# A change to a kernel

A Trainium2 kernel in Tile. Each change is traced through the code before it is run; then its result is given, and at the end why.

## The inputs

The reference program's inputs, by name, type and shape:

~~~text
L0_attn_x: float32 [2, 2048, 256]
L0_attn_qkv_w: float32 [256, 768]
L0_attn_qkv_b: float32 [768]
L0_attn_out_w: float32 [256, 256]
L0_attn_out_b: float32 [256]
L0_ffn_g1: float32 [256]
L0_ffn_be1: float32 [256]
L0_ffn_mix_w: float32 [256, 256]
L0_ffn_mix_b: float32 [256]
L0_ffn_g2: float32 [256]
L0_ffn_be2: float32 [256]
L0_ffn_router_w: float32 [256, 8]
L0_ffn_w1: float32 [8, 256, 1024]
L0_ffn_b1: float32 [8, 1024]
L0_ffn_w2: float32 [8, 1024, 256]
L0_ffn_b2: float32 [8, 256]
~~~

## The kernel

This version passes the check below. Parts that the changes do not touch are left out, as marked.

~~~python
from contextlib import ExitStack
from heapq import heappop, heappush
import concourse.bass as bass
import concourse.tile as tile
from concourse import mybir
from concourse._compat import with_exitstack
from concourse.masks import make_identity
F32 = mybir.dt.float32
F32R = mybir.dt.float32r
I32 = mybir.dt.int32
AF = mybir.ActivationFunctionType
ALU = mybir.AluOpType
AX = mybir.AxisListType
PSUM = bass.MemoryType.PSUM
P = 128
B, S, D = 2, 2048, 256
H, HD = 16, 16
G = 4
F, E = 1024, 8
NTB = B * S // 512
TPB = S // 512
NFC = F // P
EPS = 1e-5
TILE = 256
NEARLY = -(-(2 * (B * S - 512) - E * (TILE - 1)) // TILE)
NWHOLE = -(-(2 * B * S - E * (TILE - 1)) // TILE)
NHALF = (2 * B * S + E * (P - 1)) // P - 2 * NWHOLE
NTILE = NWHOLE + NHALF
NAFTER = 1
ROOM = B * S + TILE
LIST = E * ROOM + (E - 1) * TILE
BIG = 3.0e38
HIGH = -4096
ROW_BV, ROW_OB, ROW_G1, ROW_BE1, ROW_MB = range(5)
COL_BQK, COL_BSW, COL_G2, COL_BE2, COL_B1 = 0, 8, 16, 18, 20
N_COLS = COL_B1 + E * NFC
CST_COS, CST_SIN, CST_ONE, CST_SEL, CST_REV = 0, 8, 16, 24, 28
N_CST = CST_REV + E
# ... lines 39 to 55 left out
):
# ... lines 57 to 60 left out
    cp = ctx.enter_context(tc.tile_pool(name="cp", bufs=1))
    ident = cp.tile([P, P], F32, name="ident")
    make_identity(nc, ident)
    wide_rows = cp.tile([P, 2, D], F32, name="wide_rows")
    rows_sb = cp.tile([P, 5, 2], F32, name="rows_sb")
    cols_sb = cp.tile([P, N_COLS], F32, name="cols_sb")
    cst_sb = cp.tile([P, N_CST], F32, name="cst_sb")
    tri = cp.tile([P, P], F32, name="tri")
    ones = cp.tile([P, P], F32, name="ones")
    order_i = cp.tile([P, NTILE], I32, name="order_i")
    order = cp.tile([P, NTILE], F32, name="order")
    after = cp.tile([P, E, NAFTER], F32, name="after")
    base = cp.tile([P, E], F32, name="base")
    tok = cp.tile([P, NTB * 4], I32, name="tok")
    seen = cp.tile([P, E], F32, name="seen")
    lp = ctx.enter_context(tc.tile_pool(name="lists", bufs=1, space=bass.MemoryType.DRAM))
    x_list = lp.tile([LIST, D + 2], F32, name="x_list")
    acc = lp.tile([B * S + P, D], F32, name="acc")
    accv = acc[0 : B * S].rearrange("(n i p) d -> n p i d", p=P, i=4)
    none = cp.tile([P, D + 2], F32, name="none")
    none_i = cp.tile([P, 1], I32, name="none_i")
    filled: list = []
    placed: list = []
    def wait_for(ins, others):
        for other in others:
            tc.add_manual_dep(
                ins,
                other.name,
                mybir.DependencyInfo(mybir.DependencyClass.Sync, mybir.DependencyReason.DATA),
                reason="rows of the lists",
            )
    def op_mul(eng, out, a, k, op, b):
        if eng is nc.vector:
            eng.scalar_tensor_tensor(out, a, k, b, op, ALU.mult)
        else:
            t = cp.tile(list(a.shape), F32, name="op_mul", tag=f"op_mul{a.shape[1:]}")
            eng.tensor_single_scalar(t, a, k, op)
            eng.tensor_mul(out, t, b)
    def rsqrt(r, v, q, eng):
        nc.vector.tensor_single_scalar(
            q.bitcast(I32), v.bitcast(I32), 1, ALU.logical_shift_right
        )
        nc.vector.tensor_scalar(
            r.bitcast(I32), q.bitcast(I32), -1.0, float(0x5F3759DF), ALU.mult, ALU.add
        )
        nc.vector.tensor_scalar_mul(v, v, -0.5)
        for _ in range(3):
            eng.tensor_mul(q, r, r)
            eng.tensor_mul(q, q, v)
            op_mul(eng, r, q, 1.5, ALU.add, r)
    bp = ctx.enter_context(tc.tile_pool(name="chain", bufs=1))
    ps_mx = ctx.enter_context(tc.tile_pool(name="ps_mx", bufs=3, space=PSUM))
    with ExitStack() as actx:
        ep = actx.enter_context(tc.tile_pool(name="early", bufs=1))
        ap_ = actx.enter_context(tc.tile_pool(name="attn", bufs=1))
        dp = actx.enter_context(tc.tile_pool(name="stacks", bufs=1, space=bass.MemoryType.DRAM))
        ps_sc = actx.enter_context(tc.tile_pool(name="ps_sc", bufs=4, space=PSUM))
        ps_av = actx.enter_context(tc.tile_pool(name="ps_av", bufs=1, space=PSUM))
        wqk = ep.tile([P, 2, 2, H, HD], F32, name="wqk")
        wv = ep.tile([P, 2, H, HD], F32, name="wv")
        ow = bp.tile([P, 2, D], F32, name="ow")
        mixw = bp.tile([P, 2, D], F32, name="mixw")
        rw = bp.tile([P, 2, E], F32, name="rw")
        bqk = ep.tile([P, 2, 2], F32, name="bqk")
        vt: list = []
        def make_values():
            pool = ap_ if vt else ep
            t = pool.tile([P, 16, 17 * H + 16], F32, name=f"vt{len(vt)}")
            nc.gpsimd.memset(t[:, :, 17 * H :], 0.0)
            nc.gpsimd.memset(
                t[:, :, 0 : 17 * H].rearrange("p k (h c) -> p k h c", c=17)[:, :, :, HD:], 1.0
            )
            vt.append(t)
        mt = [ap_.tile([P, 4, P], F32, name=f"mt{i}", tag=f"mt{i}") for i in range(2)]
        sel = [ap_.tile([P, P], F32R, name=f"sel{i}", tag=f"sel{i}") for i in range(2)]
        x_in: dict = {}
        def load_x(b, tb):
            n = b * TPB + tb
            pool, tag, bufs = (ap_, f"km{tb % 2}", 3) if b == 0 else (ep, "x_in", 1)
            x_in[b, tb] = pool.tile([P, 4, D], F32, name=f"x_in_{n}", tag=tag, bufs=bufs)
            return nc.sync.dma_start(out=x_in[b, tb], in_=xv[n]).ins
        ET = mybir.EngineType
        IN_ORDER = {ET.PE, ET.Activation, ET.DVE, ET.SP}
        with tc.tile_pool(name="wraw", bufs=1) as wp, tc.manual_schedule(engines=IN_ORDER):
            wr = bp.tile([P, 2, H, 3, HD], F32, name="wr", tag="zx", bufs=1)
            cs = wp.tile([P, 2, H, 8], F32, name="cs")
            nc.sync.dma_start(out=cst_sb, in_=cst)
            nc.scalar.dma_start(
                out=cs.rearrange("p a h d -> p (a h d)"), in_=rope.partition_broadcast(P)
            )
            load_x(0, 0)
            nc.scalar.dma_start(
                out=wr.rearrange("p c h t d -> p c (h t d)"),
                in_=qkv_w.rearrange("(c p) n -> p c n", p=P),
            )
            nc.sync.dma_start(out=cols_sb, in_=cols)
            def rotate(eng, s):
                ins = []
                for c in range(2):
                    u1, u2 = wr[:, c, :, s, 0:8], wr[:, c, :, s, 8:16]
                    for dst, a, b_, op in (
                        (wqk[:, c, s, :, 0:8], u1, u2, ALU.subtract),
                        (wqk[:, c, s, :, 8:16], u2, u1, ALU.add),
                    ):
                        t1 = wp.tile([P, H, 8], F32, name="t1", tag=f"t1_{s}", bufs=2)
                        t2 = wp.tile([P, H, 8], F32, name="t2", tag=f"t2_{s}", bufs=2)
                        ins.append(eng.tensor_mul(t1, a, cs[:, 0]).ins)
                        eng.tensor_mul(t2, b_, cs[:, 1])
                        eng.tensor_tensor(dst, t1, t2, op)
                return ins
            for i in range(2):
                nc.gpsimd.memset(mt[i], 0.0)
            dense = bp.tile([P, 4, HD], F32, name="dense", tag="comb", bufs=1)
            nc.vector.tensor_copy(dense, ident.rearrange("p (j r) -> p j r", r=32)[:, :, 0:HD])
            dense = dense.rearrange("p j d -> p (j d)")
            rotate(nc.gpsimd, 1)
            make_values()
            nc.gpsimd.memset(none, 0.0)
            nc.gpsimd.iota(none_i, pattern=[[0, 1]], base=B * S, channel_multiplier=1)
# ... lines 180 to 194 left out
            after_i = bp.tile([P, E, NAFTER], I32, name="after_i", tag="after_i", bufs=1)
            nc.gpsimd.iota(after_i, pattern=[[ROOM, E], [P, NAFTER]], base=0, channel_multiplier=1)
            nc.gpsimd.tensor_copy(after, after_i)
            nc.gpsimd.iota(tok, pattern=[[P, NTB * 4]], base=0, channel_multiplier=1)
            nc.gpsimd.memset(seen, 0.0)
            turned_ = rotate(nc.vector, 0)
            for tb in range(1, TPB):
                wait_for(load_x(0, tb), turned_[:1])
            t3 = bp.tile([P, 2, G], F32, name="t3", tag="rest", bufs=1)
            t4 = bp.tile([P, 2, G], F32, name="t4", tag="both", bufs=1)
            for s in range(2):
                nc.vector.tensor_mul(
                    t3[:, s],
                    cols_sb[:, COL_BQK + 4 * s : COL_BQK + 4 * s + 4],
                    cst_sb[:, CST_COS : CST_COS + 4],
                )
                nc.vector.tensor_mul(
                    t4[:, s],
                    cols_sb[:, COL_BSW + 4 * s : COL_BSW + 4 * s + 4],
                    cst_sb[:, CST_SIN : CST_SIN + 4],
                )
            nc.vector.tensor_add(t3, t3, t4)
        def make_sel():
            for p in range(2):
                t5 = ap_.tile([P, 1], F32, name="t5", tag="t5", bufs=2)
                nc.vector.tensor_add(
                    t5, ident[:, 2 * p : 2 * p + 1], ident[:, 2 * p + 1 : 2 * p + 2]
                )
                for at in (64 + 2 * p, 65 + 2 * p):
                    nc.vector.tensor_add(t5, t5, ident[:, at : at + 1])
                nc.vector.tensor_copy(sel[p], t5.to_broadcast([P, P]))
        def dense_bias():
            ps = ps_sc.tile([P, 4], F32, name="ps_bqk", tag="sc")
            for gl in range(2):
                nc.tensor.matmul(
                    ps[64 * gl : 64 * gl + 64, :],
                    lhsT=dense,
                    rhs=t3.rearrange("p s (hh gl) -> p gl (s hh)", gl=2)[:, gl],
                    start=True,
                    stop=True,
                )
            nc.vector.tensor_copy(bqk.rearrange("p s hh -> p (s hh)"), ps)
        visits = [(b, qb, g) for b in range(B) for qb in range(TPB) for g in range(G)]
        NSTEP = len(visits) * 16
        AHEAD = 18
        now = [0]
        todo: list = [[], []]
        count = [0]
        def later(steps, fn, cost=0.0, urgent=False):
            count[0] += 1
            heappush(todo[0 if urgent else 1], (now[0] + steps, count[0], cost, fn))
        def work(budget):
            for heap in todo:
                while heap and heap[0][0] <= now[0] and budget > 0:
                    _, _, cost, fn = heappop(heap)
                    fn()
                    budget -= cost
        held: set = set()
        def holding(name, fn, *args):
            if name in held:
                later(1, lambda: holding(name, fn, *args))
            else:
                held.add(name)
                fn(*args)
        leading = [True]
        def bank(name, *shape):
            if leading[0]:
                return ps_sc.tile([P, *shape], F32, name=name, tag="sc")
            return ps_mx.tile([P, *shape], F32, name=name, tag="mx")
        xT: dict = {}
        stores: list = []
        stack: dict = {}
        km: dict = {}
        qm: dict = {}
        mrow: dict = {}
        def prep_x(b, tb, c):
            if c == 0:
                xT[b, tb] = ep.tile([P, 2, 512], F32, name=f"xT_{b}_{tb}", tag="xT", bufs=4)
            ps = bank("ps_x", 512)
            for i in range(4):
                nc.tensor.transpose(
                    ps[:, i * P : (i + 1) * P], x_in[b, tb][:, i, c * P : (c + 1) * P], ident
                )
            nc.scalar.copy(xT[b, tb][:, c, :], ps)
        def qk_parts(b, tb, s, hh):
            first = leading[0]
            at_once = first and hh == 0 and (s == 1 or tb == 0)
            full, hi = (
                ap_.tile([P, 512], F32, name=k, tag="ex", bufs=8)
                if first and hh == 0 and s == 1
                else ep.tile([P, 512], F32, name=k, tag=k, bufs=2)
                for k in ("full", "hi")
            )
            ps = bank("ps_qk", 512)
            def product(c):
                nc.tensor.matmul(
                    ps,
                    lhsT=wqk[:, c, s, 8 * hh : 8 * hh + 8, :].rearrange("p h d -> p (h d)"),
                    rhs=xT[b, tb][:, c, :],
                    start=(c == 0),
                    stop=(c == 1),
                )
                if c == 1:
                    nc.scalar.activation(full, ps, AF.Identity, bias=bqk[:, s, hh : hh + 1])
            def split():
                nc.vector.tensor_single_scalar(
                    hi.bitcast(I32), full.bitcast(I32), HIGH, ALU.bitwise_and
                )
                lo = full
                (nc.vector if at_once else nc.gpsimd).tensor_sub(lo, full, hi)
                name = f"st_{b}_{tb}_{s}_{hh}"
                t = dp.tile([8, HD, 4, 512], F32, name=name, tag=name)
                stack[b, tb, s, hh] = t
                parts = (hi, lo, hi, lo) if s == 0 else (hi, hi, lo, lo)
                for pair in range(2 if at_once else 0):
                    to = km[0][pair][:, tb * 512 : (tb + 1) * 512] if s else qm[0][pair]
                    to = to.bitcast(F32).rearrange("(h d r) s -> r (h d) s", d=HD, r=4)
                    for r, part in enumerate(parts):
                        (nc.sync, nc.gpsimd)[r % 2].dma_start(
                            out=to[r], in_=part[32 * pair : 32 * pair + 32, :]
                        )
                def store():
                    for r, part in enumerate(parts):
                        (nc.sync if first else nc.gpsimd).dma_start(
                            out=t[:, :, r].rearrange("h d s -> (h d) s"), in_=part
                        )
                if at_once:
                    stores.append(store)
                else:
                    store()
            return lambda: product(0), lambda: product(1), split
        def prep_qk(b, tb, s, hh):
            first, second, split = qk_parts(b, tb, s, hh)
            first()
            second()
            if leading[0]:
                split()
            else:
                later(1, split)
        def prep_v(b, kt, n=2):
            ps = bank("ps_v", n, D)
            for i in range(n):
                k = kt % 4 + i
                for c in range(2):
                    nc.tensor.matmul(
                        ps[:, i, :],
                        lhsT=xT[b, kt // 4][:, c, k * P : (k + 1) * P],
                        rhs=wv[:, c].rearrange("p h d -> p (h d)"),
                        start=(c == 0),
                        stop=(c == 1),
                    )
            nc.scalar.copy(
                vt[b][:, kt : kt + n, 0 : 17 * H].rearrange("p k (h c) -> p k h c", c=17)[
                    :, :, :, 0:HD
                ],
                ps.rearrange("p k (h d) -> p k h d", d=HD),
            )
        def load_stack(dst, b, tb, s, g, pair):
            at = 4 * (g % 2) + 2 * pair
            nc.sync.dma_start(
                out=dst.bitcast(F32),
                in_=stack[b, tb, s, g // 2][at : at + 2].rearrange("h d r s -> (h d r) s"),
            )
        def load_k(w):
            b, _, g = visits[w]
            km[w] = [
                ap_.tile([P, S], F32R, name=f"km_{w}_{pair}", tag=f"km{pair}", bufs=3)
                for pair in range(2)
            ]
            for tb in range(TPB if w else 0):
                for pair in range(2):
                    load_stack(km[w][pair][:, tb * 512 : (tb + 1) * 512], b, tb, 1, g, pair)
        def load_q(w):
            b, qb, g = visits[w]
            qm[w] = []
            for pair in range(2):
                t = ap_.tile([P, 512], F32R, name=f"qm_{w}_{pair}", tag=f"qm{pair}", bufs=3)
                qm[w].append(t)
                if w:
                    load_stack(t, b, qb, 0, g, pair)
        pm: dict = {}
        def maxima(t, half):
            w, kt = divmod(t, 16)
            i = 2 * kt + half
            qt, kb, pair = i // 8, (i // 2) % 4, i % 2
            if w == 0:
                qt, kb = kb, qt
            if i == 0:
                pm[w] = ap_.tile([P, 4, 4, 4], F32, name=f"pm_{w}", tag="pm", bufs=2)
            ps = [ps_mx.tile([P, 512], F32, name="ps_mx", tag="mx") for _ in range(2)]
            for j in range(2):
                r = slice(64 * j, 64 * j + 64)
                nc.tensor.matmul(
                    ps[j],
                    lhsT=qm[w][pair][r, qt * P : (qt + 1) * P],
# ... lines 390 to 399 left out
        def maxima_done(w):
            m = mt[w % 2]
            nm = ap_.tile([P, 4, 4], F32, name="nm", tag="nm", bufs=2)
            nc.vector.tensor_reduce(nm, pm.pop(w), AX.X, ALU.max, negate=True)
            def part(t, low):
                return t.rearrange("p i (j k l) -> p i k j l", j=2, l=2)[:, :, 0:2, :, low]
            nmv = nm.rearrange("p i (k j) -> p i k j", j=2)
# ... lines 407 to 410 left out
            def rows_of():
                ps = bank("ps_m", 512)
                for i in range(4):
                    nc.tensor.transpose(ps[:, i * P : (i + 1) * P], m[:, i, :], ident)
                t = ap_.tile([P, 512], F32R, name=f"mrow_{w}", tag="mrow", bufs=2)
                nc.scalar.copy(t, ps)
                mrow[w] = t
            later(2, rows_of, 0.5, urgent=True)
        def scores(w, kt, pair):
            sc = [ps_sc.tile([P, 512], F32, name="ps_sc", tag="sc") for _ in range(2)]
            for j in range(2):
                r = slice(64 * j, 64 * j + 64)
                nc.tensor.matmul(
                    sc[j],
                    lhsT=km[w][pair][r, kt * P : (kt + 1) * P],
                    rhs=qm[w][pair][r, :],
                    start=True,
                    stop=False,
                )
            for j in range(2):
                r = slice(64 * j, 64 * j + 64)
                nc.tensor.matmul(
                    sc[j], lhsT=sel[pair][r, :], rhs=mrow[w][r, :], start=False, stop=True
                )
            out = []
            for j in range(2):
                ex = ap_.tile([P, 512], F32, name="ex", tag="ex", bufs=8)
                nc.scalar.activation(ex, sc[j], AF.Exp, scale=0.25)
                out.append(ex)
            return out
        av_of: dict = {}
        otok: dict = {}
        def values(w, kt, exs):
            b, _, g = visits[w]
            if kt == 0:
                av_of[w] = ps_av.tile([P, 512], F32, name=f"av_{w}", tag="av")
            av = av_of[w]
            for h in range(4):
                at = 17 * (4 * g + h)
                nc.tensor.matmul(
                    av[32 * h : 32 * h + 32, :],
                    lhsT=vt[b][:, kt, at : at + 32],
                    rhs=exs[h],
                    start=(kt == 0),
                    stop=(kt == 15),
                )
            if kt == 15:
                attn_out(w)
        def attn_out(w):
            b, qb, g = visits[w]
            av = av_of.pop(w)
            avs = bp.tile([P, 512], F32, name="avs", tag="avs", bufs=2)
            nc.scalar.copy(avs, av)
            if g == 0:
                otok[b, qb] = bp.tile([P, 4, D], F32, name=f"otok_{b}_{qb}", tag="otok", bufs=1)
            def divide():
# ... lines 467 to 470 left out
                rd = bp.tile([P, 4, 4], F32, name="rd", tag="rd", bufs=2)
# ... lines 472 to 484 left out
            later(1, divide, 0.5, urgent=True)
        def turned(src, dst, c, scale, bias, name):
            ps = bank(name, 512)
            for i in range(4):
                nc.tensor.transpose(ps[:, i * P : (i + 1) * P], src(i, c), ident)
            if scale is None:
                nc.scalar.activation(dst[:, c, :], ps, AF.Identity, bias=bias(c))
            else:
                nc.scalar.activation(dst[:, c, :], ps, AF.Identity, bias=bias(c), scale=scale(c))
        def small(name, *shape):
            return bp.tile([P, *shape], F32, name=name, tag=name, bufs=1)
        def two_products(name, turned_in, w, k, sum_, mv):
# ... lines 497 to 508 left out
            def moments(i):
                st = bp.tile([P, 6], F32, name="st", tag="st", bufs=3)
                nc.vector.bn_stats(st, sum_[:, i, :])
                nc.vector.bn_aggr(mv[:, i, :], st)
# ... lines 513 to 515 left out
        def residual(b, qb):
            n = b * TPB + qb
            xres[n] = bp.tile([P, 4, D], F32, name=f"xr_{n}", tag="xr", bufs=2)
            nc.sync.dma_start(out=xres[n], in_=xv[n])
            nc.gpsimd.tensor_add(
                xres[n], xres[n], wide_rows[:, 0:1, :].to_broadcast([P, 4, D])
            )
        def block(b, qb):
# ... lines 524 to 527 left out
            oT = bp.tile([P, 2, 512], F32, name=f"oT_{n}", tag="fT", bufs=1)
# ... lines 529 to 542 left out
            def project(k):
                two_products("ps_p", oT, ow, k, xr, mv)
                if k == 1:
                    later(3, lambda: norms(n, xr, mv, eng, pitch, gap))
            for k in range(2):
                later(3 + 2 * pitch * k, lambda k=k: project(k), 2.0)
        def norms(n, xr, mv, eng, pitch, gap):
            z = bp.tile([P, 4, D], F32, name=f"z_{n}", tag="zx", bufs=1)
            x2 = bp.tile([P, 4, D], F32, name=f"x2_{n}", tag="x2", bufs=1)
            nT = bp.tile([P, 2, 512], F32, name=f"nT_{n}", tag="fT", bufs=1)
            mv2 = small("mv2", 4, 2)
            def normalize():
# ... lines 555 to 563 left out
                def scaled(i):
                    nc.scalar.activation(
                        z[:, i, :],
                        xr[:, i, :],
                        AF.Identity,
                        bias=nb[:, i : i + 1],
                        scale=r2[:, i : i + 1],
                    )
                def rest():
                    for i in range(4):
                        first(i)
                    nc.gpsimd.tensor_add(x2, xr, wide_rows[:, 1:2, :].to_broadcast([P, 4, D]))
                def first(i):
                    eng.tensor_scalar(
                        xr[:, i, :],
                        xr[:, i, :],
                        mv[:, i, 0:1],
                        r1[:, i : i + 1],
                        ALU.subtract,
                        ALU.mult,
                    )
# ... lines 585 to 602 left out
            def mix(k):
                two_products("ps_mix", nT, mixw, k, x2, mv2)
                if k == 1:
                    later(3, lambda: lists(n, xr, x2, mv2, eng, gap))
            normalize()
        def lists(n, xr, x2, mv, eng, gap):
            zx = bp.tile([P, 2, 4, D + 2], F32, name=f"zx_{n}", tag="zx", bufs=1)
            n2T = bp.tile([P, 2, 512], F32, name=f"n2T_{n}", tag="fT", bufs=1)
# ... lines 611 to 615 left out
                def scaled(i):
                    nc.scalar.activation(
                        zx[:, 0, i, 0:D],
                        x2[:, i, :],
                        AF.Identity,
                        bias=nb[:, i : i + 1],
                        scale=r[:, i : i + 1],
                    )
                def rest():
                    nc.gpsimd.tensor_add(xr, xr, x2)
                    nc.gpsimd.tensor_copy(zx[:, 0, :, D].bitcast(I32), tok[:, 4 * n : 4 * n + 4])
                    nc.gpsimd.tensor_copy(zx[:, 1, :, 0 : D + 1], zx[:, 0, :, 0 : D + 1])
# ... lines 628 to 664 left out
            def done():
                queue = nc.gpsimd if n == NTB - 1 else nc.sync
                queue.dma_start(out=accv[n], in_=xr)
                held.discard("chain")
            make_rows()
        def choose(lg, comb, n, zx, eng, then):
            NH = 4
            rev = cst_sb[:, CST_REV : CST_REV + E].unsqueeze(1).to_broadcast([P, NH, E])
            def wide(t):
                return t.unsqueeze(2).to_broadcast([P, NH, E])
            def first_max(src, one, tag):
                m, k = small(f"m{tag}", NH), small(f"k{tag}", NH)
                nc.vector.tensor_reduce(m, src, AX.X, ALU.max)
                nc.vector.tensor_tensor(one, src, wide(m), ALU.is_equal)
                nc.vector.tensor_mul(one, one, rev)
                nc.vector.tensor_reduce(k, one, AX.X, ALU.max)
                nc.vector.tensor_tensor(one, one, wide(k), ALU.is_equal)
                return m
            def over_experts(dst, src):
                if eng is nc.vector:
                    nc.vector.tensor_reduce(dst, src, AX.X, ALU.add)
                    return
                half = small("half", NH, E // 2)
                eng.tensor_add(half, src[:, :, 0:4], src[:, :, 4:8])
                eng.tensor_add(half[:, :, 0:2], half[:, :, 0:2], half[:, :, 2:4])
                eng.tensor_add(dst, half[:, :, 0], half[:, :, 1])
            one = [small(f"one{k}", NH, E) for k in range(2)]
            rest, both = small("rest", NH, E), small("both", NH, E)
            top = first_max(lg, one[0], "1")
            def second():
                nc.vector.scalar_tensor_tensor(rest, one[0], -BIG, lg, ALU.mult, ALU.add)
                first_max(rest, one[1], "2")
                eng.tensor_add(both, one[0], one[1])
                nc.vector.tensor_sub(rest, lg, wide(top))
                nc.scalar.activation(rest, rest, AF.Exp)
                later(1 if eng is nc.vector else 2, places, 0.3)
            def places():
# ... lines 702 to 723 left out
                at_i = bp.tile([P, 2, NH], I32, name="at_i", tag="at_i", bufs=2)
# ... lines 725 to 749 left out
        def fill_after():
            at = bp.tile([P, E, NAFTER], F32, name="places_after", tag="after", bufs=1)
            at_i = bp.tile([P, E, NAFTER], I32, name="after_i", tag="after_i", bufs=1)
            nc.gpsimd.tensor_add(at, after, seen.unsqueeze(2).to_broadcast([P, E, NAFTER]))
            nc.gpsimd.tensor_copy(at_i, at)
            def fill(e):
                for k in range(NAFTER):
                    ins = nc.gpsimd.indirect_dma_start(
                        out=x_list,
                        out_offset=bass.IndirectOffsetOnAxis(ap=at_i[:, e, k : k + 1], axis=0),
                        in_=none,
                        in_offset=None,
                    ).ins
                    tc.declare_no_dep(ins, group="lists", reason="after the rows of all tokens")
                    tc.add_to_no_dep_group("lists", ins)
                    wait_for(ins, recent[-1:])
                    filled.append(ins)
            for e in range(E):
# ... lines 768 to 770 left out
        taken = cp.tile([1, E + 1], F32, name="taken")
        def tile_list(n, size, short, last_list):
# ... lines 773 to 775 left out
            work_ = bp.tile([1, 1024], F32, name="tiles", tag="fT", bufs=1)
            def row(*shape):
                k, at = 1, room[0]
                for d in shape:
                    k *= d
                room[0] += k
                t = work_[:, at : at + k]
                return t if len(shape) == 1 else t.rearrange("p (a b) -> p a b", b=shape[1])
# ... lines 784 to 813 left out
            nc.vector.tensor_scalar(
                d, tiles, -1.0, float(ROOM // size), ALU.mult, ALU.add
            )
            which, start = row(n), row(n)
            if others:
                nc.vector.tensor_add(d, d, taken[:, 1:])
                nc.vector.tensor_sub(d, d, taken[:, 0:E])
            nc.vector.tensor_reduce(which, past, AX.X, ALU.add)
            nc.vector.tensor_mul(past, past, d.unsqueeze(1).to_broadcast([1, n, E]))
            nc.vector.tensor_reduce(start, past, AX.X, ALU.add)
            nc.vector.tensor_add(start, start, order[0:1, 0:n])
            if others:
                nc.vector.tensor_scalar_add(start, start, taken[:, 0:1])
            nc.vector.tensor_scalar_min(which, which, float(E - 1))
            k = len(lists_of)
            which_i = cp.tile([1, n], I32, name=f"which_{k}")
            start_i = cp.tile([1, n], I32, name=f"start_{k}")
            nc.vector.tensor_copy(which_i, which)
            nc.vector.tensor_copy(start_i, start)
            lists_of.append((which_i, start_i))
            if not last_list:
                nc.vector.tensor_sub(cnt, tiles, last)
                nc.vector.tensor_scalar(cnt, cnt, float(n), 0.0, ALU.add, ALU.max)
                nc.vector.tensor_tensor(cnt, cnt, tiles, ALU.min)
                if not others:
                    nc.vector.memset(taken, 0.0)
                nc.vector.tensor_add(taken[:, 0:E], taken[:, 0:E], cnt)
        def early_tiles():
            tile_list(NEARLY, TILE, TILE - 1, False)
        def other_tiles():
            tile_list(NWHOLE - NEARLY, TILE, TILE - 1, False)
            nc.vector.tensor_scalar_mul(taken, taken, float(TILE // P))
            tile_list(NHALF, P, 0, True)
        def no_tokens():
            ins = nc.sync.dma_start(
                out=x_list[E * ROOM :].rearrange("(a p) w -> p a w", p=P),
                in_=none.unsqueeze(1).to_broadcast([P, (LIST - E * ROOM) // P, D + 2]),
            )
            filled.append(ins.ins)
        def load_rest():
            for j, k in enumerate((ROW_OB, ROW_MB)):
                nc.sync.dma_start(
                    out=wide_rows[:, j, :], in_=rows[k * D : (k + 1) * D].partition_broadcast(P)
                )
            with nc.allow_non_contiguous_dma(reason="small vectors to columns"):
                nc.sync.dma_start(out=rows_sb, in_=rows_col)
            nc.sync.dma_start(out=ow, in_=out_w.rearrange("(c p) n -> p c n", p=P))
            nc.sync.dma_start(out=mixw, in_=mix_w.rearrange("(c p) n -> p c n", p=P))
            nc.sync.dma_start(out=rw, in_=router_w.rearrange("(c p) e -> p c e", p=P))
            for c in range(2):
                at = slice(c * P, (c + 1) * P)
                nc.gpsimd.tensor_add(mixw[:, c, at], mixw[:, c, at], ident)
        def small_steps(at, items):
            for fn, cost, *args in items:
                later(at, lambda fn=fn, args=args: fn(*args), cost)
                at += 2 if cost > 1 else 1
        def qk_items(b, tb, which):
            return [(prep_qk, 2.0, b, tb, s, hh) for s, hh in which]
        def v_items(b, tb):
            return [(prep_v, 2.0, b, kt) for kt in range(4 * tb, 4 * tb + 4, 2)]
        make_values()
        with tc.manual_schedule(engines=IN_ORDER):
            load_q(0)
            load_k(0)
            for tb in range(TPB - 1):
                for c in range(2):
                    prep_x(0, tb, c)
                if tb == 0:
                    first, second, split = qk_parts(0, 0, 0, 0)
                    first()
                    dense_bias()
                    second()
                    split()
                prep_qk(0, tb, 1, 0)
                if tb == 0:
                    for c in range(2):
                        nc.scalar.copy(wv[:, c], wr[:, c, :, 2, :])
            make_sel()
            late_q = [(TPB - 2, 1), (TPB - 1, 0), (TPB - 1, 1)]
            pieces: list = [("x", TPB - 1, c) for c in range(2)] + [("qk", TPB - 1, 1, 0)]
            more = [("qk", tb, 1, 1) for tb in range(TPB)]
            more += [("qk", tb, 0, hh) for tb in range(TPB) for hh in range(2) if (tb, hh) not in late_q][1:]
            for kt in range(16):
                if kt % 2 == 0:
                    pieces.append(more.pop(0))
                pieces.append(("v", kt))
            assert not more
            soon: list = []
            def piece():
                for item in list(soon):
                    item[0] -= 1
                    if item[0] <= 0:
                        soon.remove(item)
                        item[1]()
                if not pieces:
                    return
                item = pieces[0]
                if item[0] == "qk":
                    _, *which = pieces.pop(0)
                    first, second, split = qk_parts(0, *which)
                    pieces.insert(0, ("fn", second, split))
                    first()
                elif item[0] == "fn":
                    _, second, split = pieces.pop(0)
                    second()
                    soon.append([2, split])
                elif item[0] == "x":
                    prep_x(0, *pieces.pop(0)[1:])
                else:
                    prep_v(0, pieces.pop(0)[1], 1)
            now[0] = 0
            for k, (tb, hh) in enumerate(late_q):
                small_steps(12 + 2 * k, qk_items(0, tb, ((0, hh),)))
            for tb, at in enumerate((38, 52, 104, 168)):
                later(at - 6, lambda tb=tb: load_x(1, tb))
                small_steps(at, [(prep_x, 0.5, 1, tb, c) for c in range(2)])
                small_steps(
                    at + 3,
                    qk_items(1, tb, ((1, 0), (1, 1), (0, 0), (0, 1))) + v_items(1, tb),
                )
            for w in range(2, len(visits)):
                later(16 * w - AHEAD - 10, lambda w=w: load_k(w))
                later(16 * w - AHEAD - 6, lambda w=w: load_q(w))
            later(8, load_rest)
            later(36, lambda: nc.sync.dma_start(out=acc[B * S :], in_=none[:, 0:D]))
            later(37, no_tokens)
            def max_step(t, half):
                if t < NSTEP:
                    maxima(t, half)
            for t in range(AHEAD):
                now[0] = t - AHEAD
                if t == 8:
                    load_q(1)
                    load_k(1)
                elif 2 <= t < 7:
                    stores.pop(0)()
                for half in range(2):
                    max_step(t, half)
                    piece()
                work(1.0)
            assert not pieces and not soon and not stores
            leading[0] = False
            before = None
            for t in range(NSTEP):
                now[0] = t
                w, kt = divmod(t, 16)
                exs = scores(w, kt, 0) + scores(w, kt, 1)
                max_step(t + AHEAD, 0)
                work(1.0)
                if before is not None:
                    values(*before)
                max_step(t + AHEAD, 1)
                before = (w, kt, exs)
            values(*before)
            now[0] = NSTEP
    wtp = ctx.enter_context(tc.tile_pool(name="weights", bufs=1))
    kp = ctx.enter_context(tc.tile_pool(name="ffn", bufs=1))
    ps_h = ctx.enter_context(tc.tile_pool(name="ps_h", bufs=2, space=PSUM))
    ps_y = ctx.enter_context(tc.tile_pool(name="ps_y", bufs=2, space=PSUM))
    ps_t = ctx.enter_context(tc.tile_pool(name="ps_t", bufs=1, space=PSUM))
    x_tiles = [x_list.rearrange("(t s p) w -> t p s w", p=P, s=k) for k in (1, 2)]
    w1v = w1.rearrange("e (c p) f -> e p c f", p=P)
    w2v = w2.rearrange("e (k p) d -> e p k d", p=P)
    b1v = cols[:, COL_B1:].rearrange("p (e k) -> e p k", e=E)
    first_tile = (0, NEARLY, NWHOLE)
    def load_tile(t):
        k = sum(t >= first for first in first_tile) - 1
        which_i, start_i = lists_of[k]
        i = t - first_tile[k]
        ns = 1 if t >= NWHOLE else TILE // P
        e = nc.sync.value_load(which_i[0:1, i : i + 1], min_val=0, max_val=E - 1)
        at = nc.sync.value_load(
            start_i[0:1, i : i + 1], min_val=0, max_val=LIST // (ns * P) - 1
        )
        pool, bufs = (wtp, 2) if t < 2 else (kp, 4)
        b1 = kp.tile([P, NFC], F32, name=f"b1_{t}", tag="b1", bufs=5) if t >= 2 else wtp.tile(
            [P, NFC], F32, name=f"b1_{t}", tag="b1", bufs=2
        )
        w1t = pool.tile([P, 2, F], F32, name=f"w1_{t}", tag="w1", bufs=bufs)
        w2t = pool.tile([P, NFC, D], F32, name=f"w2_{t}", tag="w2", bufs=bufs)
        xg = wtp.tile([P, ns, D + 2], F32, name=f"xg_{t}", tag="xg", bufs=6)
        ins = nc.sync.dma_start(
            out=xg, in_=x_tiles[ns - 1][bass.ds(at, 1)].rearrange("a p s w -> (a p) s w")
        ).ins
        if t == NEARLY:
            assert len(filled) > E * NAFTER
        if t in (0, NEARLY):
            wait_for(ins, filled + placed)
        elif t < NEARLY:
            tc.declare_no_dep(ins, group="lists", reason="rows of full tiles of earlier blocks")
            tc.add_to_no_dep_group("lists", ins)
        nc.sync.dma_start(out=b1, in_=b1v[bass.ds(e, 1)].rearrange("a p k -> (a p) k"))
        nc.sync.dma_start(out=w1t, in_=w1v[bass.ds(e, 1)].rearrange("a p c f -> (a p) c f"))
        nc.sync.dma_start(out=w2t, in_=w2v[bass.ds(e, 1)].rearrange("a p k d -> (a p) k d"))
        def load_b2():
            b2t = kp.tile([P, D], F32, name=f"b2_{t}", tag="b2", bufs=6)
            nc.sync.dma_start(out=b2t, in_=b2[bass.ds(e, 1)].to_broadcast([P, D]))
            return b2t
        return xg, b1, w1t, w2t, load_b2 if t < 2 else load_b2()
    def turn_tile(t, xg):
        ns = xg.shape[1]
        xT = wtp.tile([P, 2, ns * P], F32, name=f"xT_{t}", tag="xgT", bufs=2)
        ps = ps_t.tile([P, 2, ns * P], F32, name="ps_x", tag="t")
        for c in range(2):
            for s in range(ns):
                nc.tensor.transpose(
                    ps[:, c, s * P : (s + 1) * P], xg[:, s, c * P : (c + 1) * P], ident
                )
        for c in range(2):
            nc.vector.tensor_scalar(
                xT[:, c, :],
                ps[:, c, :],
                cols_sb[:, COL_G2 + c : COL_G2 + c + 1],
                cols_sb[:, COL_BE2 + c : COL_BE2 + c + 1],
                ALU.mult,
# ... lines 1029 to 1031 left out
    def between():
        now[0] += 1
        work(1.0)
    def hidden(t, xT, b1, w1t):
        n = xT.shape[2]
        hT = kp.tile([P, NFC, n], F32, name=f"hT_{t}", tag="hT", bufs=2)
        for k in range(NFC):
            ps = ps_h.tile([P, n], F32, name="ps_h", tag="h")
# ... lines 1040 to 1050 left out
    def add_tile(t, xg, w2t, b2t, hT):
        for s in range(xg.shape[1]):
            ps = ps_y.tile([P, D], F32, name="ps_y", tag="y")
# ... lines 1054 to 1063 left out
            y = kp.tile([P, D], F32, name=f"y_{t}_{s}", tag="y", bufs=4)
# ... lines 1065 to 1075 left out
    with tc.manual_schedule(engines=IN_ORDER):
        DEPTH = 4
# ... lines 1078 to 1081 left out
        before = None
# ... lines 1083 to 1094 left out
    to = out.rearrange("(n p i) d -> n p i d", p=P, i=4)
    os_ = []
    for n in range(NTB):
        o = (
            kp.tile([P, 4, D], F32, name=f"o_{n}", tag="o", bufs=NTB - 2)
            if n >= 2
            else wtp.tile([P, 2, F], F32, name=f"o_{n}", tag="w1", bufs=2)[:, 0, :].rearrange(
# ... lines 1102 to 1106 left out
    for n, o in enumerate(os_):
        eng = nc.gpsimd if n % 2 == 0 else nc.vector
        mv = kp.tile([P, 4, 2], F32, name="mv", tag="mvz", bufs=4)
        for i in range(4):
            st = kp.tile([P, 6], F32, name="st", tag="stz", bufs=4)
            nc.vector.bn_stats(st, o[:, i, :])
            nc.vector.bn_aggr(mv[:, i, :], st)
        v, r, q, nb = (
            kp.tile([P, 4], F32, name=k, tag=k, bufs=4) for k in ("vz", "rz", "qz", "nbz")
# ... lines 1116 to 1128 left out
def _heads(vec):
    import numpy as np
    t = np.zeros((4, 32, G), vec.dtype)
    t[:, :HD, :] = vec.reshape(G, 4, HD).transpose(1, 2, 0)
    return t.reshape(P, G)
def kernel(**inputs):
# ... lines 1135 to 1149 left out
    cols = np.zeros((P, N_COLS), f32)
# ... lines 1151 to 1159 left out
    cos, sin = np.cos(freqs).astype(f32), np.sin(freqs).astype(f32)
    cst = np.zeros((P, N_CST), f32)
# ... lines 1162 to 1184 left out
    for name, v in given.items():
        v = np.ascontiguousarray(v)
        arrays[f"in_{name}"] = v
        args.append(
            nc.dram_tensor(f"in_{name}", v.shape, mybir.dt.from_np(v.dtype), kind="ExternalInput").ap()
        )
    args.append(nc.dram_tensor("out_0", (B * S, D), F32, kind="ExternalOutput").ap())
# ... lines 1192 to 1196 left out
~~~

## The check

Each version is built for the chip and then run in the instruction-level simulator with its race detector on. The run must end, and the outputs must be finite and agree with the reference within bounds. A version can fail by a data race, a semaphore race, a deadlock, NaN or inf, wrong values, a read of memory that it has not written, or a refusal by the build. The simulator fills memory that was never written with NaN and refuses most reads of bytes that still belong to an earlier tile. Tile gives a tile its slot at its first write; tiles of one tag take their slots in the order in which the code first writes them, while other ready work may be reordered; a deadlock over slots is found when the kernel is built. The race detector takes semaphore waits and drains, with what follows from them, as order. Queue order serves between TensorE's matmuls and transposes, except in the row-tile case below; on another engine it does not order a compute instruction's write after an earlier compute instruction's read, whatever the distance. It also counts as data races, when nothing orders them, two engines on one PSUM bank and 32-partition quadrant, reads included; two matmuls from different row tiles of one tiling mode into one bank and quadrant; and two Pool instructions in which different Q7 cores both read or both write the same 16 partitions, the cores being counted from each operand's start partition. A wait on an engine's compute instruction covers its earlier compute instructions. Most reads of SBUF or PSUM bytes last written under another tensor's name are refused, padding included.

## Change 1, to the kernel above

~~~diff
--- before.py
+++ after.py
@@ -139,41 +139,49 @@
             pool, tag, bufs = (ap_, f"km{tb % 2}", 3) if b == 0 else (ep, "x_in", 1)
             x_in[b, tb] = pool.tile([P, 4, D], F32, name=f"x_in_{n}", tag=tag, bufs=bufs)
             return nc.sync.dma_start(out=x_in[b, tb], in_=xv[n]).ins
+        def make_sel():
+            for p in range(2):
+                t5 = ap_.tile([P, 1], F32, name="t5", tag="t5", bufs=2)
+                nc.vector.tensor_add(
+                    t5, ident[:, 2 * p : 2 * p + 1], ident[:, 2 * p + 1 : 2 * p + 2]
+                )
+                for at in (64 + 2 * p, 65 + 2 * p):
+                    nc.vector.tensor_add(t5, t5, ident[:, at : at + 1])
+                nc.vector.tensor_copy(sel[p], t5.to_broadcast([P, P]))
         ET = mybir.EngineType
         IN_ORDER = {ET.PE, ET.Activation, ET.DVE, ET.SP}
         with tc.tile_pool(name="wraw", bufs=1) as wp, tc.manual_schedule(engines=IN_ORDER):
             wr = bp.tile([P, 2, H, 3, HD], F32, name="wr", tag="zx", bufs=1)
             cs = wp.tile([P, 2, H, 8], F32, name="cs")
-            nc.sync.dma_start(out=cst_sb, in_=cst)
-            nc.scalar.dma_start(
+            nc.sync.dma_start(
                 out=cs.rearrange("p a h d -> p (a h d)"), in_=rope.partition_broadcast(P)
             )
-            load_x(0, 0)
             nc.scalar.dma_start(
                 out=wr.rearrange("p c h t d -> p c (h t d)"),
                 in_=qkv_w.rearrange("(c p) n -> p c n", p=P),
             )
-            nc.sync.dma_start(out=cols_sb, in_=cols)
-            def rotate(eng, s):
-                ins = []
-                for c in range(2):
-                    u1, u2 = wr[:, c, :, s, 0:8], wr[:, c, :, s, 8:16]
-                    for dst, a, b_, op in (
-                        (wqk[:, c, s, :, 0:8], u1, u2, ALU.subtract),
-                        (wqk[:, c, s, :, 8:16], u2, u1, ALU.add),
-                    ):
-                        t1 = wp.tile([P, H, 8], F32, name="t1", tag=f"t1_{s}", bufs=2)
-                        t2 = wp.tile([P, H, 8], F32, name="t2", tag=f"t2_{s}", bufs=2)
-                        ins.append(eng.tensor_mul(t1, a, cs[:, 0]).ins)
-                        eng.tensor_mul(t2, b_, cs[:, 1])
-                        eng.tensor_tensor(dst, t1, t2, op)
-                return ins
+            load_x(0, 0)
+            nc.scalar.dma_start(out=cols_sb, in_=cols)
+            nc.sync.dma_start(out=cst_sb, in_=cst)
+            make_sel()
+            def rotate(s):
+                u1, u2 = wr[:, :, :, s, 0:8], wr[:, :, :, s, 8:16]
+                cos, sin = (cs[:, k].unsqueeze(1).to_broadcast([P, 2, H, 8]) for k in range(2))
+                t = [
+                    wp.tile([P, 2, H, 8], F32, name=f"t{k}", tag=f"t{k}", bufs=1) for k in range(4)
+                ]
+                first_ = nc.vector.tensor_mul(t[0], u1, cos).ins
+                nc.vector.tensor_mul(t[1], u2, sin)
+                nc.vector.tensor_mul(t[2], u2, cos)
+                nc.vector.tensor_mul(t[3], u1, sin)
+                nc.vector.tensor_sub(wqk[:, s, :, :, 0:8], t[0], t[1])
+                nc.vector.tensor_add(wqk[:, s, :, :, 8:16], t[2], t[3])
+                return first_
             for i in range(2):
                 nc.gpsimd.memset(mt[i], 0.0)
             dense = bp.tile([P, 4, HD], F32, name="dense", tag="comb", bufs=1)
             nc.vector.tensor_copy(dense, ident.rearrange("p (j r) -> p j r", r=32)[:, :, 0:HD])
             dense = dense.rearrange("p j d -> p (j d)")
-            rotate(nc.gpsimd, 1)
             make_values()
             nc.gpsimd.memset(none, 0.0)
             nc.gpsimd.iota(none_i, pattern=[[0, 1]], base=B * S, channel_multiplier=1)
@@ -197,9 +205,9 @@
             nc.gpsimd.tensor_copy(after, after_i)
             nc.gpsimd.iota(tok, pattern=[[P, NTB * 4]], base=0, channel_multiplier=1)
             nc.gpsimd.memset(seen, 0.0)
-            turned_ = rotate(nc.vector, 0)
+            turned_ = rotate(0)
             for tb in range(1, TPB):
-                wait_for(load_x(0, tb), turned_[:1])
+                wait_for(load_x(0, tb), [turned_])
             t3 = bp.tile([P, 2, G], F32, name="t3", tag="rest", bufs=1)
             t4 = bp.tile([P, 2, G], F32, name="t4", tag="both", bufs=1)
             for s in range(2):
@@ -214,15 +222,7 @@
                     cst_sb[:, CST_SIN : CST_SIN + 4],
                 )
             nc.vector.tensor_add(t3, t3, t4)
-        def make_sel():
-            for p in range(2):
-                t5 = ap_.tile([P, 1], F32, name="t5", tag="t5", bufs=2)
-                nc.vector.tensor_add(
-                    t5, ident[:, 2 * p : 2 * p + 1], ident[:, 2 * p + 1 : 2 * p + 2]
-                )
-                for at in (64 + 2 * p, 65 + 2 * p):
-                    nc.vector.tensor_add(t5, t5, ident[:, at : at + 1])
-                nc.vector.tensor_copy(sel[p], t5.to_broadcast([P, P]))
+            rotate(1)
         def dense_bias():
             ps = ps_sc.tile([P, 4], F32, name="ps_bqk", tag="sc")
             for gl in range(2):
@@ -263,6 +263,7 @@
             return ps_mx.tile([P, *shape], F32, name=name, tag="mx")
         xT: dict = {}
         stores: list = []
+        doubles: list = []
         stack: dict = {}
         km: dict = {}
         qm: dict = {}
@@ -281,7 +282,7 @@
             at_once = first and hh == 0 and (s == 1 or tb == 0)
             full, hi = (
                 ap_.tile([P, 512], F32, name=k, tag="ex", bufs=8)
-                if first and hh == 0 and s == 1
+                if first and s == 1
                 else ep.tile([P, 512], F32, name=k, tag=k, bufs=2)
                 for k in ("full", "hi")
             )
@@ -289,7 +290,7 @@
             def product(c):
                 nc.tensor.matmul(
                     ps,
-                    lhsT=wqk[:, c, s, 8 * hh : 8 * hh + 8, :].rearrange("p h d -> p (h d)"),
+                    lhsT=wqk[:, s, c, 8 * hh : 8 * hh + 8, :].rearrange("p h d -> p (h d)"),
                     rhs=xT[b, tb][:, c, :],
                     start=(c == 0),
                     stop=(c == 1),
@@ -313,13 +314,23 @@
                         (nc.sync, nc.gpsimd)[r % 2].dma_start(
                             out=to[r], in_=part[32 * pair : 32 * pair + 32, :]
                         )
-                def store():
-                    for r, part in enumerate(parts):
+                def store(which=range(4)):
+                    for r in which:
                         (nc.sync if first else nc.gpsimd).dma_start(
-                            out=t[:, :, r].rearrange("h d s -> (h d) s"), in_=part
+                            out=t[:, :, r].rearrange("h d s -> (h d) s"), in_=parts[r]
                         )
+                def double():
+                    v = (
+                        t.rearrange("h d (a b) s -> (h d) a b s", b=2)
+                        if s
+                        else t.rearrange("h d (b a) s -> (h d) a b s", b=2)
+                    )
+                    nc.sync.dma_start(out=v[:, :, 1], in_=v[:, :, 0])
                 if at_once:
                     stores.append(store)
+                elif first:
+                    store((0, 2) if s else (0, 1))
+                    doubles.append(double)
                 else:
                     store()
             return lambda: product(0), lambda: product(1), split
@@ -873,32 +884,49 @@
             return [(prep_v, 2.0, b, kt) for kt in range(4 * tb, 4 * tb + 4, 2)]
         make_values()
         with tc.manual_schedule(engines=IN_ORDER):
+            def idle(n):
+                ps = bank("ps_none", 512)
+                for _ in range(n):
+                    nc.tensor.matmul(
+                        ps,
+                        lhsT=mt[0][:, 0, :],
+                        rhs=mt[0].rearrange("p i q -> p (i q)"),
+                        start=True,
+                        stop=True,
+                    )
+            idle(6)
             load_q(0)
             load_k(0)
+            soon: list = []
             for tb in range(TPB - 1):
                 for c in range(2):
                     prep_x(0, tb, c)
                 if tb == 0:
+                    idle(1)
                     first, second, split = qk_parts(0, 0, 0, 0)
                     first()
+                    second()
                     dense_bias()
-                    second()
                     split()
-                prep_qk(0, tb, 1, 0)
+                first, second, split = qk_parts(0, tb, 1, 0)
+                first()
+                second()
+                if tb < TPB - 2:
+                    split()
+                else:
+                    soon.append([1, split])
                 if tb == 0:
                     for c in range(2):
                         nc.scalar.copy(wv[:, c], wr[:, c, :, 2, :])
-            make_sel()
             late_q = [(TPB - 2, 1), (TPB - 1, 0), (TPB - 1, 1)]
             pieces: list = [("x", TPB - 1, c) for c in range(2)] + [("qk", TPB - 1, 1, 0)]
             more = [("qk", tb, 1, 1) for tb in range(TPB)]
             more += [("qk", tb, 0, hh) for tb in range(TPB) for hh in range(2) if (tb, hh) not in late_q][1:]
             for kt in range(16):
+                pieces.append(("v", kt))
                 if kt % 2 == 0:
                     pieces.append(more.pop(0))
-                pieces.append(("v", kt))
             assert not more
-            soon: list = []
             def piece():
                 for item in list(soon):
                     item[0] -= 1
@@ -946,12 +974,16 @@
                     load_q(1)
                     load_k(1)
                 elif 2 <= t < 7:
-                    stores.pop(0)()
+                    stores.pop(1 if t < 6 else 0)()
                 for half in range(2):
                     max_step(t, half)
                     piece()
                 work(1.0)
-            assert not pieces and not soon and not stores
+            assert not pieces and not stores
+            for _, split in soon:
+                split()
+            for k, double in enumerate(doubles):
+                later(k // 2, double)
             leading[0] = False
             before = None
             for t in range(NSTEP):
@@ -959,9 +991,9 @@
                 w, kt = divmod(t, 16)
                 exs = scores(w, kt, 0) + scores(w, kt, 1)
                 max_step(t + AHEAD, 0)
-                work(1.0)
                 if before is not None:
                     values(*before)
+                work(1.0)
                 max_step(t + AHEAD, 1)
                 before = (w, kt, exs)
             values(*before)
~~~

### Trace

1. The diff, hunk by hunk.
 - `make_sel` moves ahead of the weight block. It touches `sel`, `t5` and `ident`.
 - `cs`, `wr`, `x_in`, `cols_sb` and `cst_sb` are loaded in another order, `cs` and `cols_sb` on other queues. `rotate` runs on VectorE only, with tags `t0` to `t3`, and `wqk` is indexed s before c.
 - `rotate(nc.gpsimd, 1)` goes, `wait_for` takes `[turned_]`, and `rotate(1)` follows the `t3` lines.
 - A `doubles` list appears. `full`/`hi` take tag `ex` (8 slots) for every leading s == 1. The `lhsT` index of `wqk` changes.
 - `store(which)` writes two of the four rows of `stack`, and `double` copies the other two from DRAM to DRAM.
 - `idle` adds matmuls on `mt[0]` into tag `sc`.
 - In the first block `second()` moves ahead of `dense_bias()`. The k split of tb 2 goes to `soon`, and each "v" piece comes before its "qk".
 - `stores.pop(1 if t < 6 else 0)` replaces `pop(0)`, leftover splits are flushed, and `double` is queued by `later`.
 - `values` comes before `work` in the main loop.

2. `make_sel`. Does it read anything not yet written? It reads only `ident`, which `make_identity` writes at the top, and it writes `t5` before reading it. `sel` keeps its two tiles. Closed.

3. `rotate`. `wr` is [P, 2, H, 3, HD], so `u1` is [P, 2, 16, 8]. `cs[:, k].unsqueeze(1)` is broadcast to the same shape, as are the `t` tiles and `wqk[:, s, :, :, 0:8]`. Low half = u1·cos − u2·sin and high half = u2·cos + u1·sin, the same values as before. The reader uses `wqk[:, s, c, ...]`, which matches.
 Space: the old tags took 2 × 2 × 2 × 512 = 4096 bytes, and the new ones take 4 × 1024 = 4096. The second call rewrites `t[0]` after its reader `tensor_sub`, and Tile tracks that dependency. Both calls precede every product. Closed.

4. Queue moves. `cs` is on SP ahead of x tile 0, and `cols_sb` and `cst_sb` are issued before the `t3` lines read them. `load_x(0, 1..3)` on SP waits for the first multiply of `rotate(0)`, which needs `wr` (scalar queue) and `cs` (earlier on SP). No cycle forms. Lines 180 to 194 are left out.

5. `idle(6)`. The operands are `mt[0][:, 0, :]`, 128 columns, and `mt[0]` flattened to 512 columns. `nc.gpsimd.memset(mt[i], 0.0)` has written all of it. The output is [P, 512] fp32, which is 2 KiB: one bank, as the Trainium skill's PSUM page requires of a matmul. Nothing reads the result, and only TensorE writes it. The memory use is legal.

6. The first block, tb = 0. The order of calls is now:
 - `prep_x(0, 0, 0)`, `prep_x(0, 0, 1)`, `idle(1)`;
 - `first, second, split = qk_parts(0, 0, 0, 0)`;
 - `first()`, `second()`, `dense_bias()`, `split()`.

 What does `second()` issue? It is `lambda: product(1)`. After the matmul, `product` has `if c == 1:` and then `nc.scalar.activation(full, ps, AF.Identity, bias=bqk[:, s, hh : hh + 1])`. With s = 0 and hh = 0 this reads `bqk[:, 0, 0:1]` on all 128 partitions.

7. Who has written `bqk` by then? It is created by `bqk = ep.tile([P, 2, 2], F32, name="bqk")`, with no memset beside it. Its one printed writer is the last line of `dense_bias`: `nc.vector.tensor_copy(bqk.rearrange("p s hh -> p (s hh)"), ps)`. `dense_bias` is called once, and that call now follows `second()`.
 Before the change the order was `first()`, `dense_bias()`, `second()`, so the copy preceded the activation.

8. Could the dependency still be found? Tile tracks dependencies from the access history in the order in which the code issues accesses. When the activation is traced, the history of `bqk` holds no write, so there is nothing to wait for. The later copy becomes a write after a read and is placed behind the activation.
 ScalarE and VectorE are both in `IN_ORDER`. Nothing can carry the copy ahead of its reader.

9. Could an unseen line fill `bqk`? Lines 180 to 194 lie between the `none_i` iota and the `after_i` tile. The printed path to the bias starts from `t3`, which is computed after them, and goes through `ps_bqk` to the copy. That full overwrite is the purpose of `dense_bias`. The printed lines show no other writer.

10. What would the bias hold? The ScalarE page of the Trainium skill gives the instruction as func(scale * in + bias), so the bias enters every element of `full`. Bytes never written are NaN in the simulator, and the tile has no first write to give it a slot before this read. The fault is met at the read itself, before the NaN could pass through `hi`, `lo` and `qm[0]` into the scores.

11. Later products. `qk_parts(0, 0, 1, 0)` and the rest follow `dense_bias()`, so their bias is written. Only the q product of block 0, hh = 0 is affected, and it feeds w = 0 and w = 1.

12. Pieces. There are 2 x pieces, 2 for the k of tb 3, and 8 groups of v, first, second, v: 2 + 2 + 32 = 36, equal to 18 × 2.
 - The last `second` is index 34 and puts 2 in `soon`. Index 35 lowers it to 1, and the added loop runs that split while `doubles` can still receive it.
 - k2's split runs at index 0. Its columns are first read by `maxima` at t = 8.

13. `stores`. At t = 2 the list is q, k0, k1, k2, and `pop(1)` gives k0. k3 joins at index 5. t = 3, 4 and 5 give k1, k2 and k3, and t = 6 gives q. `load_q(1)` and `load_k(1)` come at t = 8, so all rows are issued by then.

14. `ex` slots. k0 to k3 take eight. The ninth write, at index 6, can take a slot of k0, whose store was issued at index 4. A middle one, m = 2, writes at index 14 after k2's store at index 8. The last k, m = 3, writes at index 18 after k3's store at index 10. No slot cycle.

15. `double`. For s = 1 rows 0 and 2 hold hi and lo, and (a b) copies them to rows 1 and 3. For s = 0 rows 0 and 1 go to rows 2 and 3. Both match `parts`. Eight are queued from now = −1 for steps −1 to 2 at cost 0, and the first `load_k` of such rows, w = 2, comes at step 4. This closes too.

16. Main loop. `values(*before)` uses exps of the previous step whether `work` runs first or after, and `attn_out` (partly left out) then queues `divide` one step ahead either way.

17. Weighing. One fault is found: the activation of the first q product takes `bqk` as its bias before its only printed writer has been issued. It is met on every schedule, near the start of the run. The forecast is a refused read of never-written memory; a NaN on the way would be its consequence, and a build refusal is the less likely form of the same fault.

Verdict before the run: it reads memory that it has not written, or goes out of bounds (chance of passing: 3 in 100).

### Result

The version read memory that it had not written, or went out of bounds.

~~~text
RuntimeError: Attempt to read data for sbuf tensor bqk_106 (id: 26) accessed memory that's uninitialized
~~~

## Trying a fix

Steps 6 to 8 of the trace found this fault. The message's `bqk_106` is the tile `bqk`, and the uninitialized read is the `bias=bqk[:, s, hh : hh + 1]` of `second()`, issued ahead of `dense_bias()`. The repair has to put the writer first again, which restoring the order of those two calls does.

~~~diff
--- before.py
+++ after.py
@@ -906,6 +906,6 @@
                     first, second, split = qk_parts(0, 0, 0, 0)
                     first()
+                    dense_bias()
                     second()
-                    dense_bias()
                     split()
                 first, second, split = qk_parts(0, tb, 1, 0)
~~~

With `dense_bias()` ahead of `second()`, the copy into `bqk` is issued before every activation that reads it, as in the passing kernel. The bias matmuls use another `sc` tile, so the open accumulation of the first product is untouched; four slots hold both. The remaining risk is a fault that this early stop hid: the DRAM copies of `double`, the late splits, or the slots of `ex`. The trace counted these closed, so a pass is likelier. Chance of passing: 77 in 100.

The patched version passed the check.

The pass confirms the two-line reorder and, with it, the late splits, the `ex` slots and the copies of `double` that the forecast held as risks; it was not run on a chip. The patch cures the fault, because the copy into `bqk` is again issued before its reader. It gives up one part of the change: the second product's matmul now follows the bias matmuls again. No other printed place needs mending.

## Why change 1 failed

The rule is the check's own: never-written bytes may as a rule not be read as an activation's bias. Tile derives dependencies from accesses in code order, so a writer issued after its reader cannot supply the value. Before the change, `dense_bias()` stood between `first()` and `second()`, which kept the bias copy ahead of the activation.

A chip would be harmed (not run). The Trainium skill's ScalarE page computes `func(scale * in + bias)`, so leftover SBUF bytes would be added to the first q product.

The trace in hindsight. Steps 6 and 7 decided it. Step 8 explains why Tile cannot mend the order, and step 10 rightly expected the refusal at the read, before a NaN could spread.

Recounted, these hold: 4096 bytes of `t` tiles before and after, 2 + 2 + 32 = 36 pieces, 8 doubles on steps −1 to 2, `load_k(2)` at step 4.

Step 9 rested partly on left-out lines 180 to 194; the message settles that nothing there had filled `bqk`. Step 4 left the same lines open. The patched version keeps the other edits of change 1, and its pass agrees with the closings in steps 12 to 16.

To carry over. When calls are reordered, open each closure and list every read it makes, such as an activation's bias after the last product; then check that the writer of each operand is still issued before it.
